# A change to a kernel

A Trainium2 kernel in raw Bass. Each change is traced through the code before it is run; then its result is given, and at the end why.

## The inputs

From the reference program:

~~~python
kernel_name = 'mk_gnn_ffn_d1_gnn_r32_80f084'
~~~

The reference program's inputs, by name, type and shape:

~~~text
x: float32 [3125, 256]
src: int32 [53125]
dst: int32 [53125]
edge_attr_16: float32 [53125, 16]
L0_gnn_ee_w1: float32 [5, 16, 256]
L0_gnn_ee_b1: float32 [5, 256]
L0_gnn_ee_w2: float32 [5, 256, 256]
L0_gnn_ee_b2: float32 [5, 256]
L0_gnn_eps: float32 [5]
L0_gnn_mlp_w1: float32 [5, 256, 512]
L0_gnn_mlp_b1: float32 [5, 512]
L0_gnn_bn1_g: float32 [5, 512]
L0_gnn_bn1_b: float32 [5, 512]
L0_gnn_mlp_w2: float32 [5, 512, 256]
L0_gnn_mlp_b2: float32 [5, 256]
L0_gnn_bn_g: float32 [5, 256]
L0_gnn_bn_b: float32 [5, 256]
L0_ffn_sW1: float32 [256, 256]
L0_ffn_sb1: float32 [256]
L0_ffn_sW2: float32 [256, 128]
L0_ffn_sb2: float32 [128]
L0_ffn_sW3: float32 [128, 256]
L0_ffn_sb3: float32 [256]
L0_ffn_eW1: float32 [4, 256, 128]
L0_ffn_eb1: float32 [4, 128]
L0_ffn_eW2: float32 [4, 128, 64]
L0_ffn_eb2: float32 [4, 64]
L0_ffn_eW3: float32 [4, 64, 256]
L0_ffn_eb3: float32 [4, 256]
L0_ffn_gW: float32 [256, 4]
L0_ffn_gb: float32 [4]
~~~

## The kernel

This version passes the check below. Parts that the changes do not touch are left out, as marked.

~~~python
import concourse.bass as bass
from concourse import mybir
from contextlib import ExitStack
F32 = mybir.dt.float32
F32R = mybir.dt.float32r
I32 = mybir.dt.int32
ALU = mybir.AluOpType
ACT = mybir.ActivationFunctionType
AX = mybir.AxisListType.X
ds = bass.ds
N, D, DE, L, E = 3125, 256, 16, 5, 53125
D2 = 2 * D
TP = 125
NT = N // TP
# ... lines 15 to 19 left out
assert NG % UN == 0 and N == NT * TP and E == EC * TP
# ... lines 21 to 23 left out
BIG = 3.0e38
CH = [(t, min(4, NT - t)) for t in range(0, NT, 4)]
NCH = len(CH)
# ... lines 27 to 32 left out
NBLK = -(-(E + TAIL) // (2 * BLK)) * 2
EP = NBLK * BLK
ATT_B = [(b, min(8, NBLK - b)) for b in range(0, NBLK, 8)]
# ... lines 36 to 38 left out
V_B1, V_G1, V_BB1, V_B2, V_G2, V_BB2, V_EPS, V_FLOOR, NV = 0, 4, 8, 12, 14, 16, 18, 19, 20
NE, EH1, EH2, SH1, SH2 = 4, 128, 64, 256, 128
class Link:
    def __init__(self, eng, sem, base=0):
        self.eng, self.sem, self.base, self.n = eng, sem, base, 0
# ... lines 44 to 47 left out
def gnn_moe_kernel(nc, x, src, dst, edge_attr, ee_w1, ee_b1, ee_w2, ee_b2, eps, mlp_w1, mlp_b1,
# ... lines 49 to 51 left out
    with ctx:
        def sb(name, shape, dt=F32):
            return ctx.enter_context(nc.sbuf_tensor(name, shape, dt))
        def sem(name):
            return ctx.enter_context(nc.semaphore(name))
# ... lines 57 to 59 left out
        table = nc.dram_tensor("node_table", [N, D], F32, kind="Internal").ap()
        h = sb("h", [128, NT, D])
        agg = sb("agg", [128, NT, D])
        u = sb("u", [128, 4, N])
        u_flat = u[:, :, :].rearrange("p f n -> p (f n)")
        agg_flat = agg[:, :, :].rearrange("p t d -> p (t d)")
        z2 = agg_flat[:, 0:2 * N].rearrange("p (f n) -> p f n", f=2)
        node_tab = u_flat[:, 0:NT * D].rearrange("p (t d) -> p t d", d=D)
        yT = u_flat[:, 0:2 * N].rearrange("p (f n) -> p f n", f=2)
        ATT_W = NBLK * Q * DE
        att_all = u_flat[:, 0:ATT_W].rearrange("p (b q w) -> p b q w", q=Q, w=DE)
# ... lines 71 to 76 stand in the diff
        ones = sb("ones", [128, 128])
        part_id = sb("part_id", [128, 1])
        w1_high = sb("w1_high", [128, 1])
        w1_low = sb("w1_low", [128, 1])
        vec_all = sb("vec_all", [128, L, NV])
# ... lines 82 to 101 left out
        def carve(*shape):
# ... lines 103 to 106 left out
            assert carve.at <= NT * D
# ... lines 108 to 116 left out
        w1_raw = sb("w1_raw", [KA, D])
        w1_h = sb("w1_h", [KA, D], F32R)
        w1_l = sb("w1_l", [KA, D], F32R)
        w1_s = sb("w1_s", [KA, D], F32R)
        w2_raw = sb("w2_raw", [128, 2, D])
        w2_h = sb("w2_h", [128, 2, D], F32R)
        w2_l = sb("w2_l", [128, 2, D], F32R)
        b2_all = sb("b2_all", [128, D])
        m1 = sb("m1", [128, 2, D2])
        m2 = sb("m2", [128, 4, D])
# ... lines 127 to 131 left out
        e_sb = sb("e_sb", [128, 4, 2, D])
        msg_h = sb("msg_h", [128, 2, 2, D], F32R)
        msg_l = sb("msg_l", [128, 2, 2, D], F32R)
        pick = sb("pick", [128, 2, 2, TP + 1], F32R)
        zT = sb("zT", [128, 2, 2, 500])
        v = sb("v", [128, 2, 4, 500])
        st1 = sb("st1", [128, 4, NCH, 6])
        st2 = sb("st2", [128, 2, NCH, 6])
        mv = sb("mv", [128, NT, 2])
        st_ln = sb("st_ln", [128, NT, 6])
        r_a, r_b, r_y, r_t, r_s, r_o = (sb(f"r{k}", [128, NT]) for k in range(6))
        sW1_s = sb("sW1_s", [128, 2, SH1])
        sW2_s = sb("sW2_s", [128, 2, SH2])
        sW3_s = sb("sW3_s", [128, D])
        eW1_s = sb("eW1_s", [128, NE, 2, EH1])
        eW2_s = sb("eW2_s", [128, NE, 2 * EH2])
        eW3_s = sb("eW3_s", [128, 2, D])
# ... lines 149 to 154 left out
        b_out = sb("b_out", [1 + NE, D])
        lg = sb("lg", [128, NT, NE])
        pr = sb("pr", [128, NT, NE])
        rk = sb("rk", [128, NE, NT])
        cmp = sb("cmp", [128, NT])
# ... lines 160 to 165 stand in the diff
        ps = ctx.enter_context(nc.psum_tensor("ps", [128, 8, 512], F32))
        edges_in, x_in, vec_in, moe_in = sem("edges_in"), sem("x_in"), sem("vec_in"), sem("moe_in")
# ... lines 168 to 174 left out
        att_here, att_again = sem("att_here"), sem("att_again")
        staged_att = [sem(f"staged_att{b}") for b in range(2)]
        scattered = [sem(f"scattered{b}") for b in range(2)]
        d_pre, d_lay, d_moe = sem("d_pre"), sem("d_lay"), sem("d_moe")
# ... lines 179 to 185 stand in the diff
        m_in = sem("m_in")
        at_in = [sem(f"at_in{b}") for b in range(UN)]
# ... lines 188 to 194 left out
        v_made, z2_mm, z2_ev, bn2_ready = sem("v_made"), sem("z2_mm"), sem("z2_ev"), sem("bn2_ready")
        zn_made, zn_tr = sem("zn_made"), sem("zn_tr")
        xr_in, y_made, y_tr, y_ev0, y_ev1 = sem("xr_in"), sem("y_made"), sem("y_tr"), sem("y_ev0"), sem("y_ev1")
        lg_mm, lg_ev, ex_ask, ex_done, w_made = (sem("lg_mm"), sem("lg_ev"), sem("ex_ask"),
# ... lines 199 to 206 stand in the diff
            link(nc.vector.tensor_tensor(t, y, y, ALU.mult))
            link(nc.vector.tensor_tensor(t, t, a, ALU.mult))
# ... lines 209 to 232 stand in the diff
            eng.wait_ge(flag_made, 1)
            return eng.value_load(unsorted[0:1, 0:1], min_val=0, max_val=E) > 0
        def load_attributes(sp, a, loaded):
            for k, (b0, nb) in enumerate(ATT_B):
                whole = min(b0 + nb, FULL)
                if a is edge_attr:
                    sp.dma_start(att_all[:, b0:whole, :, :].rearrange("p b q w -> p b (q w)"),
                                 a[b0 * BLK:whole * BLK, :].rearrange("(b p q) w -> p b (q w)", p=128, q=Q))\
                        .then_inc(loaded(k), 16)
                else:
                    for b in range(b0, whole):
                        sp.dma_start(att_all[:, b, :, :], a[b * BLK:(b + 1) * BLK, :]
                                     .rearrange("(p q) w -> p q w", q=Q)).then_inc(loaded(k), 16)
                if b0 <= FULL < b0 + nb:
# ... lines 247 to 251 left out
        def loads_of(k):
            b0, nb = ATT_B[k]
            return (1 if b0 < FULL else 0) + (2 if b0 <= FULL < b0 + nb else 0)
        def raw_of(k, half):
            b0, nb = ATT_B[k]
            b0, nb = b0 + half * nb // 2, nb // 2
            return att_all[:, b0:b0 + nb, :, :].rearrange("p b q w -> p (b q) w").unsqueeze(2)\
                .to_broadcast([128, nb * Q, 2, DE])
        def hl_of(k, half):
            return att_hl[:, k % 2, 0:ATT_B[k][1] // 2 * Q, half * 4 * DE:(half + 1) * 4 * DE]\
                .rearrange("p k (a w) -> p k a w", a=2)
        VEC_IN = 16 * (4 * 3 + 2 * 3 + 1)
        def load_edge_weights(sp, l):
# ... lines 265 to 271 left out
            sp.dma_start(b2_all[:, :], ee_b2[ds(l, 1), :].to_broadcast([128, D])).then_inc(w_in, 16)
        W_LOADS = 8
        def edge_weights_high(act, l):
            act.wait_ge(w_in, (l + 1) * 16 * W_LOADS)
            nc.scalar.copy(w1_h[:, :], w1_raw[:, :]).then_inc(w_high, 1)
            nc.scalar.copy(w2_h[:, :, :], w2_raw[:, :, :]).then_inc(w_high, 1)
        def edge_weights_low(link, dve, l):
            vc = nc.vector
            dve.wait_ge(w_high, (l + 1) * 2)
            link(vc.tensor_tensor(w1_l[:, :], w1_raw[:, :], w1_h[:, :].bitcast(F32), ALU.subtract))
            link(vc.tensor_scalar(w1_raw[:, :], w1_h[:, :].bitcast(F32), w1_high[0:KA, :], None, ALU.mult))
            link(vc.scalar_tensor_tensor(out=w1_s[:, :], in0=w1_l[:, :].bitcast(F32), scalar=w1_low[0:KA, :],
                                         in1=w1_raw[:, :], op0=ALU.mult, op1=ALU.add))
            vc.tensor_tensor(w2_l[:, :, :], w2_raw[:, :, :], w2_h[:, :, :].bitcast(F32),
                             ALU.subtract).then_inc(w_ready, 1)
        with nc.Block() as block:
            @block.sync
            def _(sp):
                sp.dma_start(dst_i, dst.rearrange("(p c) -> p c", p=TP)).then_inc(edges_in, 16)
# ... lines 291 to 299 stand in the diff
                    for f in range(k):
                        sp.dma_start(vec_all[:, :, col + f],
                                     a[:, f * 128:(f + 1) * 128].rearrange("l p -> p l")).then_inc(vec_in, 16)
                sp.dma_start(vec_all[:, :, V_EPS], eps.unsqueeze(0).to_broadcast([128, L])).then_inc(vec_in, 16)
                branch = is_unsorted(sp)
                with sp.If(branch):
# ... lines 306 to 319 left out
                    sp.dma_start(ends_d[0:E, :], rec[:, 0:ATT]).then_inc(ends_out, 16)
                    for k in range(len(ATT_B)):
# ... lines 322 to 327 stand in the diff
                moe = [(sW1_s[:, :, :], sW1.rearrange("(k p) f -> p k f", p=128)),
                       (sW2_s[:, :, :], sW2.rearrange("(k p) f -> p k f", p=128)),
# ... lines 330 to 337 left out
                for e in range(NE):
                    half = slice((e % 2) * EH2, (e % 2 + 1) * EH2)
# ... lines 340 to 345 left out
                sp.wait_ge(vec_in, VEC_IN)
                sp.wait_ge(moe_in, 16 * len(moe))
                for b in range(2):
                    sp.wait_ge(att_out[b], 32 * ((len(ATT_B) + 1 - b) // 2))
                sp.wait_ge(ends_out, 32)
            @block.gpsimd
            def _(pool):
                gp = nc.gpsimd
                gp.memset(lower[:, :], 1.0).then_inc(pool_own, 1)
                gp.memset(ones[:, :], 1.0).then_inc(pool_own, 1)
                gp.memset(ident[:, :], 0.0).then_inc(pool_own, 1)
                gp.memset(sel[:, :, :], 0.0).then_inc(pool_own, 1)
                pool.wait_ge(pool_own, 4)
                gp.affine_select(out=ident[:, :], in_=ident[:, :], compare_op=ALU.not_equal, fill=1.0,
                                 base=0, pattern=[[-1, 128]], channel_multiplier=1).then_inc(consts, 1)
                gp.affine_select(out=lower[:, :], in_=lower[:, :], compare_op=ALU.is_gt, fill=0.0,
                                 base=0, pattern=[[1, 128]], channel_multiplier=-1).then_inc(consts, 1)
                gp.affine_select(out=sel[:, :, :].rearrange("p q (r c) -> p q r c", r=2),
                                 in_=sel[:, :, :].rearrange("p q (r c) -> p q r c", r=2),
                                 compare_op=ALU.not_equal, fill=1.0, base=1,
                                 pattern=[[2, 2], [1, 2], [0, EH2]], channel_multiplier=-1).then_inc(consts, 1)
                gp.iota(iota_n[:, :], pattern=[[1, TP]], base=0, channel_multiplier=0,
                        allow_small_or_imprecise_dtypes=True).then_inc(consts, 1)
                gp.iota(part_id[:, :], pattern=[[0, 1]], base=0, channel_multiplier=1,
                        allow_small_or_imprecise_dtypes=True).then_inc(consts, 1)
                gp.iota(g_iota[:, :], pattern=[[1, NG]], base=0, channel_multiplier=0,
                        allow_small_or_imprecise_dtypes=True).then_inc(consts, 1)
                branch = is_unsorted(pool)
                with pool.If(branch):
                    def scatter(k, b, turn):
                        pool.wait_ge(staged, 3 * (k + 1))
                        pool.wait_ge(staged_att[b], 16 * turn)
                        pool.sem_inc(pool_pace)
                        for c in range(SB):
                            gp.indirect_dma_start(
                                rec, bass.IndirectOffsetOnAxis(ap=stage_ix[0:TP, b, c:c + 1], axis=0),
                                stage[0:TP, b, c, :], None).then_inc(scattered[b], 16)
                    with pool.Fori(0, NSB // 2) as i:
# ... lines 384 to 390 stand in the diff
                act.dma_start(ends_d[E:E + TAIL, :].unsqueeze(0), pad).then_inc(ends_out, 16)
                branch = is_unsorted(act)
# ... lines 393 to 407 left out
                    stage_block(NSB - 1, 0)
                with act.Else():
# ... lines 410 to 417 stand in the diff
                    if k >= 2:
                        act.wait_ge(att_tr, k - 1)
                    for half in range(2):
                        nc.scalar.copy(hl_of(k, half)[..., 0:DE].bitcast(F32R), raw_of(k, half)).then_inc(att_high, 1)
                def evacuate(k):
                    b, (b0, nb) = k % 2, ATT_B[k]
# ... lines 424 to 426 left out
                    nc.scalar.copy(att_t[b][:, 0:nb // 2 * BLK].rearrange("p (r c q) -> p r c q", c=128, q=Q),
                                   ps[:, 4 * b:4 * b + nb // 2, :].rearrange("p r (q c) -> p r c q", q=Q))\
                        .then_inc(att_ev, 1)
                    act.wait_ge(att_ev, k + 1)
                    for half in range(2):
                        start, width = (b0 + half * nb // 2) * BLK, nb // 2 * BLK
                        act.dma_start(attr_t[:, start:start + width],
                                      att_t[b][half * 64:(half + 1) * 64, 0:width]).then_inc(att_out[b], 16)
                high_part(0)
                for k in range(len(ATT_B)):
# ... lines 437 to 442 stand in the diff
                link = Link(dve, d_pre)
                vc.memset(eW2_s[:, :, :], 0.0).then_inc(zeros_made, 1)
                vc.memset(att_all[:, FULL:NBLK, :, :], 0.0).then_inc(zeros_made, 1)
                link(vc.memset(pad[:, :, SRC], 0.0))
                vc.memset(pad[:, :, DST], float(2 * N)).then_inc(zeros_made, 1)
# ... lines 448 to 457 left out
                vc.tensor_reduce(breaks[0:TP, 0:1], bucket[:, 0:EC - 1], AX, ALU.add).then_inc(d_pre, 1)
# ... lines 459 to 461 left out
                for b in range(NT):
# ... lines 463 to 465 left out
                    vc.tensor_scalar(m, dst_f, float((b + 1) * TP), 0.0, ALU.is_lt, ALU.add,
                                     accum_out=upto[0:TP, b:b + 1]).then_inc(d_pre, 1)
                dve.wait_ge(d_pre, link.n)
                link(vc.tensor_tensor(breaks[:, 0:1], breaks[:, 0:1], breaks[:, 1:2], ALU.add))
# ... lines 470 to 477 left out
                link(vc.tensor_scalar(cnt_i[:, :], cnt[:, :], float(GS - 1), None, ALU.add))
# ... lines 479 to 482 left out
                link(vc.scalar_tensor_tensor(out=slack[:, :], in0=groups[:, :], scalar=-float(GS), in1=cnt[:, :],
                                             op0=ALU.mult, op1=ALU.add))
                link(vc.tensor_scalar(slack_b[:, :], ones[0:NT, :], slack[:, 0:1], None, ALU.mult))
                dve.wait_ge(groups_summed, 1)
                link(vc.tensor_tensor(groups_end[:, :], groups[:, :], ps[0:NT, 3, 0:1], ALU.add))
# ... lines 488 to 490 left out
                link(vc.scalar_tensor_tensor(out=first_f[:, :], in0=g_iota[0:1, :], scalar=float(GS),
                                             in1=ps[0:1, 4, 0:NG], op0=ALU.mult, op1=ALU.add))
# ... lines 493 to 497 left out
                link(vc.tensor_tensor(w1_high[:, :], w1_high[:, :], w1_low[:, :], ALU.add))
                link(vc.tensor_scalar(w1_low[:, :], w1_high[:, :], -1.0, 1.0, ALU.mult, ALU.add))
                branch = is_unsorted(dve)
                with dve.If(branch):
# ... lines 502 to 505 left out
                    for b in range(1, NT):
                        chain(vc.scalar_tensor_tensor(out=bucket, in0=dst_f, scalar=float(b * TP), in1=bucket,
                                                      op0=ALU.is_ge, op1=ALU.add))
                    chain(vc.memset(offset[:, :], -1.0))
                    chain(vc.tensor_tensor(offset[0:TP, :], offset[0:TP, :], ps[0:TP, 2, 0:NT], ALU.add))
                    chain(vc.tensor_tensor(offset[0:TP, 1:NT], offset[0:TP, 1:NT], ps[0:TP, 6, 0:NT - 1], ALU.add))
                    for b in range(NT):
                        chain(vc.tensor_scalar(mask, bucket, float(b), None, ALU.is_equal))
                        chain(vc.tensor_tensor_scan(prefix, ones_c, mask, 0.0, ALU.mult, ALU.add))
                        chain(vc.tensor_scalar(prefix, prefix, offset[0:TP, b:b + 1], None, ALU.add))
# ... lines 516 to 534 stand in the diff
                pe.wait_ge(consts, 6)
                nc.tensor.matmul(ps[0:NT, 0, 0:1], tile_part[0:TP, :], ones[0:TP, 0:1], start=True, stop=True)
                nc.tensor.matmul(ps[0:1, 1, 0:1], breaks[:, 0:1], ones[:, 0:1], start=True, stop=True)
                nc.tensor.matmul(ps[:, 2, 0:NT], lower[:, :], tile_part[:, :], start=True, stop=True)
                nc.tensor.matmul(ps[:, 6, 0:NT], ones[0:TP, :], upto[0:TP, :], start=True, stop=True)\
                    .then_inc(parts_summed, 1)
                pe.wait_ge(groups_made, 1)
                nc.tensor.matmul(ps[0:NT, 3, 0:1], lower[0:NT, 0:NT], groups[:, :], start=True, stop=True)\
                    .then_inc(groups_summed, 1)
                pe.wait_ge(ended_made, 1)
                nc.tensor.matmul(ps[:, 4, 0:NG], slack_b[:, :], ended[:, :], start=True, stop=True)
                nc.tensor.matmul(ps[:, 5, 0:NG], ones[0:NT, :], ended[:, :], start=True, stop=True)\
                    .then_inc(ended_summed, 1)
                for k, (b0, nb) in enumerate(ATT_B):
                    b = k % 2
                    pe.wait_ge(att_low, 2 * k + 2)
                    if k >= 2:
                        pe.wait_ge(att_ev, k - 1)
                    for r in range(nb // 2):
                        for q in range(Q):
                            last = nc.tensor.transpose(ps[:, 4 * b + r, q * 128:(q + 1) * 128],
                                                       att_hl[:, b, r * Q + q, :], ident[:, :])
                    last.then_inc(att_tr, 1)
# ... lines 558 to 569 left out
        def make_table(engine, t0, nt):
            engine.tensor_tensor(node_tab[0:TP, t0:t0 + nt, :], h[0:TP, t0:t0 + nt, :],
                                 b2_all[0:TP, :].unsqueeze(1).to_broadcast([TP, nt, D]), ALU.add)\
# ... lines 573 to 575 left out
        with nc.Block() as block:
            @block.sync
            def _(sp):
                def load_slots(g, b):
                    first = sp.value_load(first_edge[0:1, ds(g, 1)], min_val=0, max_val=E)
                    sp.dma_start(at[0:4 * DE, b, :].bitcast(F32), attr_t[:, ds(first, GS)]).then_inc(at_in[b], 16)
                    sp.dma_start(meta[:, b, :, :].bitcast(F32), ends_d[ds(first, GS), :]
                                 .rearrange("(j p) w -> p j w", j=2)).then_inc(meta_in[b], 16)
                def store_table(chunks_before):
                    for c, (t0, nt) in enumerate(CH):
                        sp.wait_ge(tab_made, chunks_before + c + 1)
                        sp.dma_start(table.rearrange("(t p) d -> p t d", p=TP)[:, t0:t0 + nt, :],
                                     node_tab[0:TP, t0:t0 + nt, :]).then_inc(tab_out, 16)
                for b in range(UN):
                    load_slots(b, b)
                store_table(0)
                with sp.Fori(0, L) as l:
                    for k in range(2):
                        sp.dma_start(m1[:, k, :], mlp_w1[ds(l, 1), k * 128:(k + 1) * 128, :]
                                     .rearrange("a p f -> (a p) f")).then_inc(m_in, 16)
                    for k in range(4):
                        sp.dma_start(m2[:, k, :], mlp_w2[ds(l, 1), k * 128:(k + 1) * 128, :]
                                     .rearrange("a p f -> (a p) f")).then_inc(m_in, 16)
                    sp.wait_ge(w_ready, l + 1)
                    sp.sem_inc(sp_pace)
                    load_edge_weights(sp, (l + 1) % L)
                    with sp.Fori(1, NIT) as i:
                        for b in range(UN):
                            g = i * UN + b
                            sp.wait_ge(mm1, l * NG + g - (UN - 1))
                            sp.wait_ge(picked, l * NG + g - (UN - 1))
                            sp.wait_ge(msg_high, l * NG + g - (UN - 1))
                            sp.sem_inc(sp_pace)
                            load_slots(g, b)
                    sp.wait_ge(mm1, (l + 1) * NG)
                    sp.wait_ge(picked, (l + 1) * NG)
                    sp.wait_ge(msg_high, (l + 1) * NG)
                    sp.sem_inc(sp_pace)
                    for b in range(UN):
                        load_slots(b, b)
                    store_table((l + 1) * NCH)
            @block.gpsimd
            def _(pool):
                with pool.Fori(0, L) as l:
                    pool.wait_ge(tab_out, (l + 1) * 16 * NCH)
                    pool.sem_inc(pool_pace)
                    def gather(g, i, b):
                        pool.wait_ge(meta_in[b], (l * NIT + i + 1) * 16)
                        pool.wait_ge(e_out, l * NG + g + 1)
                        pool.sem_inc(pool_pace)
                        for j in range(2):
                            nc.gpsimd.indirect_dma_start(
                                e_sb[:, b % 4, j, :], None, table,
                                bass.IndirectOffsetOnAxis(ap=meta[:, b, j, SRC:SRC + 1], axis=0),
                                compute_op=ALU.add).then_inc(gathered[b % 4], 16)
                    with pool.Fori(0, NIT) as i:
                        for b in range(UN):
                            gather(i * UN + b, i, b)
                    for c, (t0, nt) in enumerate(CH):
                        pool.wait_ge(w_in, (l + 2) * 16 * W_LOADS)
                        pool.wait_ge(h_rows, (l + 1) * NT + t0 + nt)
                        make_table(nc.gpsimd, t0, nt)
            def z2_out(act, l, c):
                t0, nt = CH[c]
                n = nt * TP
                for f in range(2):
                    act.wait_ge(z2_mm, l * NCH * 2 + c * 2 + f + 1)
# ... lines 643 to 645 left out
            def _(act):
                with act.Fori(0, L) as l:
# ... lines 648 to 681 left out
                    def z_out(c):
                        n = CH[c][1] * TP
                        act.wait_ge(z_tr, l * NCH + c + 1)
                        if c >= 2:
                            act.wait_ge(u_mm, l * NCH * 4 + (c - 1) * 4)
                        nc.scalar.copy(zT[:, c % 2, 0, 0:n], ps[:, 6, 0:n]).then_inc(z_ev0, 1)
                    z_out(0)
                    for c, (t0, nt) in enumerate(CH):
                        n = nt * TP
                        if c + 1 < NCH:
                            z_out(c + 1)
                        for f in range(4):
                            act.wait_ge(u_mm, l * NCH * 4 + c * 4 + f + 1)
                            nc.scalar.activation(u[:, f, t0 * TP:t0 * TP + n], ps[:, f, 0:n], ACT.Identity,
                                                 bias=vec[:, V_B1 + f:V_B1 + f + 1]).then_inc(u_ev, 1)
                    edge_weights_high(act, l + 1)
                    sqrt_for(act, 128, 4, l * 2 + 2)
                    act.wait_ge(bn1_ready, l + 1)
                    for c, (t0, nt) in enumerate(CH):
                        n = nt * TP
                        if c >= 2:
                            act.wait_ge(z2_mm, l * NCH * 2 + (c - 1) * 2)
                        for f in range(4):
                            nc.scalar.activation(v[:, c % 2, f, 0:n], u[:, f, t0 * TP:t0 * TP + n], ACT.Relu,
                                                 bias=r_o[:, f:f + 1], scale=r_s[:, f:f + 1]).then_inc(v_made, 1)
                        if c >= 1:
                            z2_out(act, l, c - 1)
                    z2_out(act, l, NCH - 1)
                    sqrt_for(act, 128, 2, l * 2 + 3)
                    act.wait_ge(bn2_ready, l + 1)
                    for c, (t0, nt) in enumerate(CH):
                        for f in range(2):
# ... lines 714 to 719 stand in the diff
                link(nc.vector.tensor_tensor(r_t[:, 0:n], mv[:, 0:n, 0], r_s[:, 0:n], ALU.mult))
                nc.vector.tensor_tensor(r_o[:, 0:n], vec[:, v_b:v_b + n], r_t[:, 0:n], ALU.subtract)\
                    .then_inc(ready, 1)
            @block.vector
            def _(dve):
                vc = nc.vector
                for t0, nt in CH:
                    make_table(vc, t0, nt)
                with dve.Fori(0, L) as l:
                    CL = 1 + 14 + 4 + 3
                    link = Link(dve, d_lay, l * CL)
                    link(vc.tensor_copy(vec[:, :], vec_all[:, ds(l, 1), :].rearrange("p a v -> p (a v)")))
# ... lines 732 to 752 left out
                    def add_sums(g, b):
# ... lines 754 to 759 left out
                        dst_tile = agg[0:TP, ds(t, 1), :].rearrange("p a d -> p (a d)")
                        vc.tensor_tensor(dst_tile, dst_tile, ps[0:TP, 4 + b % 2, 0:D], ALU.add).then_inc(added, 1)
                    hidden_low(0, 0)
                    def step(g, i, b):
                        if has(g, 1):
                            hidden_low(g + 1, (b + 1) % 2)
                        if isinstance(g, int) and g < 3:
                            third = slice(g * NT // 3, (g + 1) * NT // 3)
                            vc.tensor_scalar(agg[0:TP, third, :], h[0:TP, third, :], vec[0:TP, V_EPS:V_EPS + 1],
# ... lines 769 to 781 left out
                    def z_out(c):
                        n = CH[c][1] * TP
                        dve.wait_ge(z_tr, l * NCH + c + 1)
                        if c >= 2:
                            dve.wait_ge(u_mm, l * NCH * 4 + (c - 1) * 4)
                        vc.tensor_copy(zT[:, c % 2, 1, 0:n], ps[:, 7, 0:n]).then_inc(z_ev1, 1)
                    z_out(0)
                    for c, (t0, nt) in enumerate(CH):
# ... lines 790 to 792 left out
                        for f in range(4):
                            dve.wait_ge(u_ev, l * NCH * 4 + c * 4 + f + 1)
                            last = vc.bn_stats(st1[:, f, c, :], u[:, f, t0 * TP:t0 * TP + n])
                    link(last)
                    dve.sem_inc(dve_pace)
# ... lines 798 to 802 left out
                    for c, (t0, nt) in enumerate(CH):
                        for f in range(2):
                            dve.wait_ge(z2_ev, l * NCH * 2 + c * 2 + f + 1)
                            last = vc.bn_stats(st2[:, f, c, :], z2[:, f, t0 * TP:(t0 + nt) * TP])
                    link(last)
                    dve.sem_inc(dve_pace)
# ... lines 809 to 812 left out
                    for t in range(NT):
# ... lines 814 to 817 left out
                        last.then_inc(h_rows, 1)
                    dve.wait_ge(h_rows, (l + 2) * NT)
                    assert link.n == CL, link.n
            @block.tensor
            def _(pe):
                with pe.Fori(0, L) as l:
                    pe.wait_ge(w_ready, l + 1)
                    pe.wait_ge(h_rows, (l + 1) * NT)
# ... lines 826 to 847 left out
                    def sums(g, b):
# ... lines 849 to 853 left out
                        for n, (j, m) in enumerate(((0, msg_h), (0, msg_l), (1, msg_h), (1, msg_l))):
                            last = nc.tensor.matmul(ps[0:TP, 4 + s, 0:D], pick[:, s, j, 0:TP], m[:, s, j, :],
# ... lines 856 to 869 left out
                    def z_transposed(c):
                        t0, nt = CH[c]
                        for half in range(2):
                            for t in range(nt):
                                last = nc.tensor.transpose(ps[:, 6 + half, t * TP:(t + 1) * TP],
                                                           agg[0:TP, t0 + t, half * 128:(half + 1) * 128],
# ... lines 876 to 878 left out
                    for c, (t0, nt) in enumerate(CH):
                        n = nt * TP
                        pe.wait_ge(z_ev0, l * NCH + c + 1)
                        pe.wait_ge(z_ev1, l * NCH + c + 1)
                        if c + 1 < NCH:
                            z_transposed(c + 1)
                        for f in range(4):
                            if c >= 1:
                                pe.wait_ge(u_ev, l * NCH * 4 + (c - 1) * 4 + f + 1)
                            for k in range(2):
                                last = nc.tensor.matmul(ps[:, f, 0:n], m1[:, k, f * 128:(f + 1) * 128],
                                                        zT[:, c % 2, k, 0:n], start=(k == 0), stop=(k == 1))
                            last.then_inc(u_mm, 1)
                    for c, (t0, nt) in enumerate(CH):
                        n = nt * TP
                        pe.wait_ge(v_made, l * NCH * 4 + c * 4 + 4)
                        if c >= 2:
                            pe.wait_ge(z2_ev, l * NCH * 2 + (c - 1) * 2)
                        for f in range(2):
# ... lines 898 to 900 left out
                            last.then_inc(z2_mm, 1)
                    for c, (t0, nt) in enumerate(CH):
                        pe.wait_ge(zn_made, l * NCH * 2 + c * 2 + 2)
                        for t in range(t0, t0 + nt):
                            if t >= 4:
                                pe.wait_ge(h_rows, (l + 1) * NT + t - 3)
# ... lines 907 to 910 left out
        with nc.Block() as block:
            @block.sync
            def _(sp):
                for b in range(UN):
                    sp.wait_ge(at_in[b], 16 * (L * NIT + 1))
# ... lines 916 to 922 stand in the diff
                                 agg[0:TP, t0:t0 + nt, :]).then_inc(out_done, 16)
                sp.wait_ge(out_done, 16 * NCH)
            def h1_of(c):
                return zT[:, c % 2, :, :]
            def e1_of(c):
                return v[:, c % 2, :, :]
            h2_all = u_flat[:, 6400:7400].rearrange("p (s n) -> p s n", s=2)
            e2_all = u_flat[:, 7400:9400].rearrange("p (s q n) -> p s q n", s=2, q=2)
            def e2_of(c):
                return e2_all[:, c % 2, :, :]
            def units(c):
                t0, nt = CH[c]
                n = nt * TP
                y = [yT[:, k, t0 * TP:t0 * TP + n] for k in range(2)]
                got = [([(sW1_s[:, k, f * 128:(f + 1) * 128], y[k]) for k in range(2)],
                        sb1_s[:, f:f + 1], h1_of(c)[:, f, 0:n]) for f in range(2)]
                got += [([(eW1_s[:, e, k, :], y[k]) for k in range(2)],
                         eb1_s[:, e:e + 1], e1_of(c)[:, e, 0:n]) for e in range(NE)]
                got += [([(sW2_s[:, k, :], h1_of(c)[:, k, 0:n]) for k in range(2)],
                         sb2_s[:, 0:1], h2_all[:, c % 2, 0:n])]
                got += [([(eW2_s[:, 2 * q + r, :], e1_of(c)[:, 2 * q + r, 0:n]) for r in range(2)],
                         eb2_s[:, q:q + 1], e2_of(c)[:, q, 0:n]) for q in range(2)]
                return got
            @block.vector
# ... lines 947 to 959 stand in the diff
                                     gb_s[0:TP, :].unsqueeze(1).to_broadcast([TP, nt, NE]), ALU.add)\
                        .then_inc(lg_ev, 1)
                dve.wait_ge(lg_ev, NCH)
                mx, sm = r_a[0:TP, 0:NT], r_s[0:TP, 0:NT]
# ... lines 964 to 967 left out
                vc.tensor_tensor(g_, g_, over(mx), ALU.subtract).then_inc(ex_ask, 1)
                dve.wait_ge(ex_done, 1)
                link(vc.tensor_reduce(sm, p_, AX, ALU.add))
# ... lines 971 to 973 left out
                for j in range(NE):
                    for k in range(j + 1, NE):
                        link(vc.tensor_tensor(cmp[0:TP, :], pr[0:TP, :, j], pr[0:TP, :, k], ALU.is_ge))
                        link(vc.tensor_tensor(rk[0:TP, k, :], rk[0:TP, k, :], cmp[0:TP, :], ALU.add))
                        link(vc.tensor_tensor(cmp[0:TP, :], pr[0:TP, :, k], pr[0:TP, :, j], ALU.is_gt))
                        link(vc.tensor_tensor(rk[0:TP, j, :], rk[0:TP, j, :], cmp[0:TP, :], ALU.add))
                link(vc.tensor_reduce(mx, p_, AX, ALU.max))
                vc.tensor_tensor(g_, p_, over(mx), ALU.subtract).then_inc(ex_ask, 1)
# ... lines 982 to 984 left out
                link(vc.tensor_reduce(sm, p_, AX, ALU.add))
                link(vc.reciprocal(sm, sm))
                link(vc.memset(w5[0:TP, :, 0:1], 1.0))
                vc.tensor_tensor(w5[0:TP, :, 1:1 + NE], p_, over(sm), ALU.mult).then_inc(w_made, 1)
                nd = 0
                for c, (t0, nt) in enumerate(CH):
# ... lines 991 to 1000 left out
                    for t in range(t0, t0 + nt):
                        nd += 1
# ... lines 1003 to 1011 stand in the diff
                for c, (t0, nt) in enumerate(CH):
                    n = nt * TP
                    act.wait_ge(y_tr, c + 1)
                    nc.scalar.copy(yT[:, 0, t0 * TP:t0 * TP + n], ps[:, 2 * (c % 2), 0:n]).then_inc(y_ev0, 1)
                for k in range(2):
                    act.wait_ge(ex_ask, k + 1)
                    nc.scalar.activation(pr[0:TP, :, :], lg[0:TP, :, :], ACT.Exp).then_inc(ex_done, 1)
                na = 0
                for c, (t0, nt) in enumerate(CH):
                    if c >= 2:
                        act.wait_ge(out_made, CH[c - 1][0])
                    for _, bias, where in units(c):
                        na += 1
                        act.wait_ge(a_mm, na)
                        nc.scalar.activation(where, ps[:, (na - 1) % 4, 0:nt * TP], ACT.Relu, bias=bias)\
# ... lines 1027 to 1035 stand in the diff
                    for half in range(2):
                        for t in range(nt):
                            last = nc.tensor.transpose(ps[:, 2 * (c % 2) + half, t * TP:(t + 1) * TP],
# ... lines 1039 to 1044 stand in the diff
                        pe.wait_ge(lg_ev, c - 1)
                    for t in range(nt):
                        for k in range(2):
                            last = nc.tensor.matmul(ps[0:TP, 4 + c % 2, t * NE:(t + 1) * NE],
# ... lines 1049 to 1055 stand in the diff
                    if nd >= 4:
                        s, value = readers[nd - 4]
# ... lines 1058 to 1061 left out
                for c, (t0, nt) in enumerate(CH):
                    readers += [(d_ev, 3 * c + k + 1) for k in range(3)]
                    readers += [(out_made, t + 1) for t in range(t0, t0 + nt)]
                for c, (t0, nt) in enumerate(CH):
                    n = nt * TP
                    for k, (terms, _, _) in enumerate(units(c)):
# ... lines 1068 to 1071 left out
                        if na >= 4:
                            pe.wait_ge(a_ev, na - 3)
                        for m, (w, r) in enumerate(terms):
                            last = nc.tensor.matmul(ps[:, na % 4, 0:n], w, r, start=(m == 0),
# ... lines 1076 to 1082 stand in the diff
                                                           w5[0:TP, t0 + t, :], ident[0:TP, 0:TP])
                            last.then_inc(d_mm, 1)
# ... lines 1085 to 1091 left out
                    for t in range(nt):
                        cols = slice(t * TP, (t + 1) * TP)
# ... lines 1094 to 1097 left out
                        for m, (w, r) in enumerate(terms):
                            last = nc.tensor.matmul(ps[0:TP, b, 0:D], w, r, start=(m == 0), stop=(m == 3))
# ... lines 1100 to 1120 left out
~~~

## The check

Each version is built for the chip and then run in the instruction-level simulator with its race detector on. The run must end, and the outputs must be finite and agree with the reference within bounds. A version can fail by a data race, a semaphore race, a deadlock, NaN or inf, wrong values, a read of memory that it has not written, or a refusal by the build. The simulator fills memory that was never written with NaN and refuses most reads of bytes that still belong to an earlier tile.

## Change 1, to the kernel above

~~~diff
--- before.py
+++ after.py
@@ -71,6 +71,8 @@
         scratch = [u_flat[0:TP, ATT_W + k * EC:ATT_W + (k + 1) * EC] for k in range(10)]
         dst_f, bucket, mask, prefix, rank, part, ones_c = scratch[:7]
         src_i, dst_i, place_i = (a.bitcast(I32) for a in scratch[7:])
+        x_rest = u_flat[:, NT * D:]
+        XT = (4 * N - NT * D) // D
         ident = sb("ident", [128, 128])
         iota_n = sb("iota_n", [128, TP])
         lower = sb("lower", [128, 128])
@@ -160,6 +162,9 @@
         w5 = sb("w5", [128, NT, 1 + NE])
         sel = sb("sel", [1 + NE, 2, 128])
         wT = sb("wT", [1 + NE, 2, 500])
+        x_parts = [(x_rest[0:TP, 0:XT * D].rearrange("p (t d) -> p t d", d=D), slice(0, XT)),
+                   (zT[0:TP, :, :, :].rearrange("p s a c -> p (s a c)")[:, 0:(NT - XT) * D]
+                    .rearrange("p (t d) -> p t d", d=D), slice(XT, NT))]
         att_t = [e_sb[:, :, :, :].rearrange("p a b c -> p (a b c)"),
                  v[:, :, :, :].rearrange("p a b c -> p (a b c)")]
         pad = v[0:1, :, :, :].rearrange("p a b c -> p (a b c)")[:, 2048:2048 + 2 * TAIL]            .rearrange("p (n w) -> p n w", w=2)
@@ -179,7 +184,7 @@
         att_loaded = [sem(f"att_loaded{k}") for k in range(len(ATT_B))]
         att_high, att_low, att_tr, att_ev = sem("att_high"), sem("att_low"), sem("att_tr"), sem("att_ev")
         att_out = [sem(f"att_out{b}") for b in range(2)]
-        sqrt_ask, sqrt_done, norm_ready = sem("sqrt_ask"), sem("sqrt_done"), sem("norm_ready")
+        sqrt_ask, sqrt_done = sem("sqrt_ask"), sem("sqrt_done")
         agg_set = sem("agg_set")
         h_rows, tab_made, tab_out = sem("h_rows"), sem("tab_made"), sem("tab_out")
         w_in, w_high, w_ready = sem("w_in"), sem("w_high"), sem("w_ready")
@@ -199,8 +204,8 @@
                                                  sem("ex_done"), sem("w_made"))
         a_mm, a_ev, d_mm, d_ev = sem("a_mm"), sem("a_ev"), sem("d_mm"), sem("d_ev")
         out_made, out_done = sem("out_made"), sem("out_done")
-        def rsqrt(link, dve, var, rows, n, asked):
-            a, b, y, t = (r[0:rows, 0:n] for r in (r_a, r_b, r_y, r_t))
+        def rsqrt(link, dve, var, rows, n, asked, c0=0):
+            a, b, y, t = (r[0:rows, c0:c0 + n] for r in (r_a, r_b, r_y, r_t))
             link(nc.vector.tensor_scalar(a, var, EPS, None, ALU.add))
             nc.vector.reciprocal(b, a).then_inc(sqrt_ask, 1)
             dve.wait_ge(sqrt_done, asked)
@@ -209,24 +214,23 @@
             link(nc.vector.tensor_scalar(t, t, -0.5, 1.5, ALU.mult, ALU.add))
             link(nc.vector.tensor_tensor(y, y, t, ALU.mult))
             return y
-        def sqrt_for(act, rows, n, asked):
+        def sqrt_for(act, rows, n, asked, c0=0):
             act.wait_ge(sqrt_ask, asked)
-            nc.scalar.activation(r_y[0:rows, 0:n], r_b[0:rows, 0:n], ACT.Sqrt).then_inc(sqrt_done, 1)
-        def norm_stats(link, dve, a, asked, ready):
-            for t in range(NT):
+            nc.scalar.activation(r_y[0:rows, c0:c0 + n], r_b[0:rows, c0:c0 + n], ACT.Sqrt).then_inc(sqrt_done, 1)
+        def norm_stats(link, a, t0, nt):
+            for t in range(t0, t0 + nt):
                 nc.vector.bn_stats(st_ln[0:TP, t, :], a[0:TP, t, :]).then_inc(link.sem, 1)
-            link.n += NT
+            link.n += nt
+        def norm_scales(link, dve, t0, nt, asked):
             dve.wait_ge(link.sem, link.base + link.n)
-            for t in range(NT):
+            for t in range(t0, t0 + nt):
                 nc.vector.bn_aggr(mv[0:TP, t, :], st_ln[0:TP, t, :]).then_inc(link.sem, 1)
-            link.n += NT
+            link.n += nt
             dve.wait_ge(link.sem, link.base + link.n)
-            rsqrt(link, dve, mv[0:TP, :, 1], TP, NT, asked)
-            dve.sem_inc(ready)
-        def norm_apply(pool, a, o, nth, ready, made):
-            pool.wait_ge(ready, nth)
-            for t in range(NT):
-                nc.gpsimd.tensor_scalar(o[0:TP, t, :], a[0:TP, t, :], mv[0:TP, t, 0:1], r_y[0:TP, t:t + 1],
+            rsqrt(link, dve, mv[0:TP, t0:t0 + nt, 1], TP, nt, asked, t0)
+        def norm_apply(a, o, t0, nt, made):
+            for t in range(t0, t0 + nt):
+                nc.vector.tensor_scalar(o[0:TP, t, :], a[0:TP, t, :], mv[0:TP, t, 0:1], r_y[0:TP, t:t + 1],
                                         ALU.subtract, ALU.mult).then_inc(made, 1)
         ctx.enter_context(nc.allow_non_contiguous_dma(reason="small vectors and slot records"))
         def is_unsorted(eng):
@@ -291,9 +295,9 @@
                 sp.dma_start(dst_next[0:TP - 1, :], dst[EC:E].rearrange("(p c) -> p c", c=EC)[:, 0:1])\
                     .then_inc(edges_in, 16)
                 sp.dma_start(src_i, src.rearrange("(p c) -> p c", p=TP)).then_inc(edges_in, 16)
-                sp.dma_start(h[0:TP, :, :], x.rearrange("(t p) d -> p t d", p=TP)).then_inc(x_in, 16)
                 sp.wait_ge(zeros_made, 3)
                 load_attributes(sp, edge_attr, lambda k: att_loaded[k])
+                sp.dma_start(h[0:TP, :, :], x.rearrange("(t p) d -> p t d", p=TP)).then_inc(x_in, 16)
                 load_edge_weights(sp, 0)
                 for col, k, a in ((V_B1, 4, mlp_b1), (V_G1, 4, bn1_g), (V_BB1, 4, bn1_b),
                                   (V_B2, 2, mlp_b2), (V_G2, 2, bn_g), (V_BB2, 2, bn_b)):
@@ -322,6 +326,9 @@
                         sp.wait_ge(att_loaded[k], 16 * loads_of(k))
                     load_attributes(sp, rec[:, ATT:RW], lambda k: att_again)
                     sp.wait_ge(att_again, 16 * (FULL + 2))
+                for k in range(len(ATT_B)):
+                    sp.wait_ge(att_loaded[k], 16 * loads_of(k))
+                    sp.sem_inc(att_here)
                 for k in range(len(ATT_B)):
                     sp.wait_ge(att_loaded[k], 16 * loads_of(k))
                     sp.sem_inc(att_here)
@@ -384,7 +391,6 @@
                         scatter(2 * i, 0, i + 1)
                         scatter(2 * i + 1, 1, i + 1)
                     scatter(NSB - 1, 0, NSB // 2 + 1)
-                norm_apply(pool, h, h, 1, norm_ready, h_rows)
             @block.scalar
             def _(act):
                 act.wait_ge(zeros_made, 3)
@@ -410,8 +416,6 @@
                     act.wait_ge(ends_made, 2)
                     act.dma_start(ends_d[0:E, :].rearrange("(p c) w -> p c w", p=TP), ends[0:TP, :, :])\
                         .then_inc(ends_out, 16)
-                edge_weights_high(act, 0)
-                sqrt_for(act, TP, NT, 1)
                 def high_part(k):
                     b0, nb = ATT_B[k]
                     act.wait_ge(att_here, k + 1)
@@ -437,6 +441,9 @@
                     if k + 1 < len(ATT_B):
                         high_part(k + 1)
                     evacuate(k)
+                    if k == NCH:
+                        sqrt_for(act, TP, NT, 1)
+                edge_weights_high(act, 0)
             @block.vector
             def _(dve):
                 vc = nc.vector
@@ -516,19 +523,27 @@
                         chain(vc.tensor_tensor(part, mask, prefix, ALU.mult))
                         chain(vc.tensor_tensor(rank, rank, part, ALU.add))
                     vc.tensor_copy(place_i, rank).then_inc(places_made, 1)
-                dve.wait_ge(vec_in, VEC_IN)
-                link(vc.tensor_scalar(vec_all[:, :, V_EPS], vec_all[:, :, V_EPS], 1.0, None, ALU.add))
-                link(vc.memset(vec_all[:, :, V_FLOOR], 0.0))
-                link(vc.memset(vec_all[:, L - 1:L, V_FLOOR], -BIG))
-                edge_weights_low(link, dve, 0)
-                dve.wait_ge(x_in, 16)
-                norm_stats(link, dve, h, 1, norm_ready)
-                for k, (b0, nb) in enumerate(ATT_B):
+                def low_parts(k):
                     for half in range(2):
                         dve.wait_ge(att_high, 2 * k + half + 1)
                         hl = hl_of(k, half)
                         vc.tensor_tensor(hl[..., DE:2 * DE], raw_of(k, half), hl[..., 0:DE], ALU.subtract)\
                             .then_inc(att_low, 1)
+                for k in range(len(ATT_B)):
+                    low_parts(k)
+                    if k == 1:
+                        dve.wait_ge(x_in, 16)
+                    if 1 <= k <= NCH:
+                        norm_stats(link, h, *CH[k - 1])
+                    if k == NCH:
+                        norm_scales(link, dve, 0, NT, 1)
+                for c in CH:
+                    norm_apply(h, h, *c, h_rows)
+                edge_weights_low(link, dve, 0)
+                dve.wait_ge(vec_in, VEC_IN)
+                link(vc.tensor_scalar(vec_all[:, :, V_EPS], vec_all[:, :, V_EPS], 1.0, None, ALU.add))
+                link(vc.memset(vec_all[:, :, V_FLOOR], 0.0))
+                link(vc.memset(vec_all[:, L - 1:L, V_FLOOR], -BIG))
             @block.tensor
             def _(pe):
                 pe.wait_ge(parts_made, 2)
@@ -714,6 +729,10 @@
                             a = z2[:, f, t0 * TP:(t0 + nt) * TP]
                             nc.scalar.activation(a, a, ACT.Identity, bias=r_o[:, f:f + 1],
                                                  scale=r_s[:, f:f + 1]).then_inc(zn_made, 1)
+                act.wait_ge(v_made, L * NCH * 4)
+                act.wait_ge(z2_mm, L * NCH * 2)
+                for rows, tiles in x_parts:
+                    act.dma_start(rows, x.rearrange("(t p) d -> p t d", p=TP)[:, tiles, :]).then_inc(xr_in, 16)
             def bn_affine(link, dve, n, v_g, v_b, asked, ready):
                 y = rsqrt(link, dve, mv[:, 0:n, 1], 128, n, asked)
                 link(nc.vector.tensor_tensor(r_s[:, 0:n], y, vec[:, v_g:v_g + n], ALU.mult))
@@ -916,7 +935,6 @@
                     sp.wait_ge(meta_in[b], 16 * (L * NIT + 1))
                 sp.wait_ge(w_in, 16 * W_LOADS * (L + 1))
                 sp.wait_ge(tab_out, 16 * NCH * (L + 1))
-                sp.dma_start(node_tab[0:TP, :, :], x.rearrange("(t p) d -> p t d", p=TP)).then_inc(xr_in, 16)
                 for c, (t0, nt) in enumerate(CH):
                     sp.wait_ge(out_made, t0 + nt)
                     sp.dma_start(out.rearrange("(t p) d -> p t d", p=TP)[:, t0:t0 + nt, :],
@@ -947,13 +965,25 @@
             def _(dve):
                 vc = nc.vector
                 link = Link(dve, d_moe)
-                dve.wait_ge(xr_in, 16)
-                link(vc.tensor_tensor(h[0:TP, :, :], h[0:TP, :, :], node_tab[0:TP, :, :], ALU.add))
-                norm_stats(link, dve, h, 2 * L + 2, norm_ready)
+                dve.wait_ge(xr_in, 32)
+                for rows, tiles in x_parts:
+                    link(vc.tensor_tensor(h[0:TP, tiles, :], h[0:TP, tiles, :], rows, ALU.add))
+                for c in CH:
+                    norm_stats(link, h, *c)
+                norm_scales(link, dve, 0, NT, 2 * L + 2)
+                def y_out(c):
+                    t0, nt = CH[c]
+                    dve.wait_ge(y_tr, c + 1)
+                    vc.tensor_copy(yT[:, 1, t0 * TP:(t0 + nt) * TP], ps[:, 2 * (c % 2) + 1, 0:nt * TP])\
+                        .then_inc(y_ev1, 1)
+                norm_apply(h, agg, *CH[0], y_made)
+                norm_apply(h, agg, *CH[1], y_made)
+                y_out(0)
                 for c, (t0, nt) in enumerate(CH):
-                    n = nt * TP
-                    dve.wait_ge(y_tr, c + 1)
-                    vc.tensor_copy(yT[:, 1, t0 * TP:t0 * TP + n], ps[:, 2 * (c % 2) + 1, 0:n]).then_inc(y_ev1, 1)
+                    if c + 2 < NCH:
+                        norm_apply(h, agg, *CH[c + 2], y_made)
+                    if c + 1 < NCH:
+                        y_out(c + 1)
                     dve.wait_ge(lg_mm, c + 1)
                     vc.tensor_tensor(lg[0:TP, t0:t0 + nt, :],
                                      ps[0:TP, 4 + c % 2, 0:nt * NE].rearrange("p (t e) -> p t e", e=NE),
@@ -1003,9 +1033,6 @@
                         dve.wait_ge(d_mm, nd)
                         vc.tensor_tensor(agg[0:TP, t, :], ps[0:TP, 4 + (nd - 1) % 4, 0:D], h[0:TP, t, :],
                                          ALU.add).then_inc(out_made, 1)
-            @block.gpsimd
-            def _(pool):
-                norm_apply(pool, h, agg, 2, norm_ready, y_made)
             @block.scalar
             def _(act):
                 sqrt_for(act, TP, NT, 2 * L + 2)
@@ -1027,9 +1054,9 @@
                             .then_inc(a_ev, 1)
             @block.tensor
             def _(pe):
-                pe.wait_ge(y_made, NT)
-                for c, (t0, nt) in enumerate(CH):
-                    n = nt * TP
+                def y_transposed(c):
+                    t0, nt = CH[c]
+                    pe.wait_ge(y_made, t0 + nt)
                     if c >= 2:
                         pe.wait_ge(y_ev0, c - 1)
                         pe.wait_ge(y_ev1, c - 1)
@@ -1039,6 +1066,11 @@
                                                        agg[0:TP, t0 + t, half * 128:(half + 1) * 128],
                                                        ident[0:TP, 0:TP])
                     last.then_inc(y_tr, 1)
+                y_transposed(0)
+                for c, (t0, nt) in enumerate(CH):
+                    n = nt * TP
+                    if c + 1 < NCH:
+                        y_transposed(c + 1)
                     pe.wait_ge(y_ev0, c + 1)
                     pe.wait_ge(y_ev1, c + 1)
                     if c >= 2:
@@ -1049,7 +1081,6 @@
                                                     yT[:, k, (t0 + t) * TP:(t0 + t + 1) * TP], gW_s[:, k, :],
                                                     start=(k == 0), stop=(k == 1))
                     last.then_inc(lg_mm, 1)
-                pe.wait_ge(w_made, 1)
                 na, nd = 0, 0
                 def bank_d():
                     nonlocal nd
@@ -1076,7 +1107,9 @@
                                                     stop=(m == len(terms) - 1))
                         last.then_inc(a_mm, 1)
                         na += 1
-                        if k == 1:
+                        if k == len(units(c)) - 1:
+                            if c == 0:
+                                pe.wait_ge(w_made, 1)
                             b = bank_d()
                             for t in range(nt):
                                 last = nc.tensor.transpose(ps[0:1 + NE, b, t * TP:(t + 1) * TP],
~~~

### Trace

1. Hunks in order.
- `x_rest`, `XT`: a view of `u_flat` from column 6400.
- `x_parts`: that view plus part of `zT`.
- `norm_ready` is removed.
- `rsqrt`, `sqrt_for`: column offset `c0` on r_a, r_b, r_y, r_t.
- `norm_stats` is split, and `norm_apply` moves from gpsimd to vector.
- sync: the load of x into `h` moves behind `zeros_made` and the attribute loads.
- sync: a second loop over `att_here`.
- gpsimd: the first-block `norm_apply` is gone.
- scalar: `edge_weights_high(act, 0)` goes last, and `sqrt_for` runs at k == NCH.
- vector: low parts are interleaved with the statistics, then the applies, then weights and vec_all.
- scalar, second block: two DMAs of x on `xr_in`.
- sync, third block: the DMA of x into `node_tab` is gone.
- vector, third block: waits `xr_in` 32, then staggered `norm_apply` and `y_out`.
- gpsimd, third block: removed.
- tensor: `y_transposed` is pipelined; `w_made` moves to c == 0; the `k == 1` branch becomes the last unit.

2. Sizes of the x views. NT = 25, D = 256 and 4N = 12500, so the rest is 6100 columns and XT = 23. The first part covers columns 6400 to 12287. The second holds 2 tiles, 512 of the 2000 columns of zT per partition. Slices 0:23 and 23:25 cover all 25 tiles, so shapes and bounds hold.

3. Does the doubled `att_here` loop release something early? The first added trip k waits `att_loaded[k]`, then increments, so value k+1 appears only after chunk k landed. In the unsorted case both loops stand after `sp.wait_ge(att_again, ...)`. The second loop only raises the value beyond what the printed `act.wait_ge(att_here, k + 1)` asks. All increments come from one queue in order, so it is redundant and harmless.

4. First block, scalar against vector. CH has 7 chunks, so NCH = 7. E = 53125 needs at least 104 blocks of 512 (the transposes fill 4 x 128 columns of a bank), so ATT_B has at least 13 entries and k = 7 exists. At k = 7 vector finishes `low_parts(7)`, takes statistics of CH[6], runs `bn_aggr`, increments `sqrt_ask` and waits `sqrt_done` 1. Scalar at k = 7 runs `high_part(8)` (needs att_tr 7) and `evacuate(7)` (att_tr 8). Tensor needs att_low 16 for that, which vector has already given. Then `sqrt_for` runs. No cycle there.

5. End of the first block. Vector waits w_high 2 only after all low parts, and scalar reaches `edge_weights_high` only after all evacuations. Those need low parts already issued. At k = 1 vector waits x_in, whose DMA sync issues with no dependence on low parts. Statistics k = 1..7 take CH[0]..CH[6], all 25 tiles. `dve.wait_ge(link.sem, link.base + link.n)` stands before bn_aggr and again before rsqrt. Rsqrt's last operations go through `link`, as a same-engine read of a fresh scalar needs a wait or an explicit drain. The applies add 25 to h_rows, the starting value the second block expects. The gpsimd operation becomes a vector `tensor_scalar` with two fp32 [P,1] scalars, legal on SBUF.

6. Second block, scalar's DMAs into u columns 6400 onward and zT. The readers of u are the v activations, closed by `act.wait_ge(v_made, L * NCH * 4)` = 140. The bn_stats readers are closed through `bn1_ready`. The readers of zT are the tensor matmuls, and scalar has waited every `u_mm` value. Matmuls complete in program order, and z2_mm 70 comes later still. Node table columns 0..6399 are outside the destination. These writes are ordered.

7. Third block, later overwriters of those bytes. `h2_all` (6400:7400), `e2_all` and h1 in zT are written by scalar after `a_mm`. That follows the y transposes, which follow `y_made`, which follows the linked adds reading x_parts. Closed by the chain starting at `dve.wait_ge(xr_in, 32)`.

8. The removed DMA into `node_tab` carried an ordering, so what depended on it? Before, sync did `sp.wait_ge(tab_out, 16 * NCH * (L + 1))` = 672, then loaded x into node_tab with xr_in. Vector waited xr_in, then came y_made, y_tr and the writes of yT. Every write to yT was thereby after the final table stores. Now the x loads come from scalar in the second block, whose waits are v_made and z2_mm only. Who else waits for tab_out 672?

9. Last trip l = 4 of the second block. Gpsimd waits `tab_out` at (l + 1) * 112 = 560 at its top. Later, tiles are added to `node_tab` by `make_table`, and `store_table((l + 1) * NCH)` = store_table(35) issues seven more DMAs reading `node_tab[0:TP, t0:t0 + nt, :]`. Their seven increments of 16 lift tab_out to 672. Sync issues them and leaves the block. No later printed trip of gpsimd waits for 672.

10. Does the end of the block order those reads? Third-block sync still waits for at_in, meta_in, w_in and tab_out left over from the second block, so their completion is evidently not taken as given at the block's end. The Trainium skill's DMA page ("DMA: Bandwidth & Descriptors") says the ordering available to an author is the completion semaphore; issue on a queue gives none. The builder's end-of-block behaviour toward DMAs is not printed.

11. The bytes. node_tab is u_flat columns 0..6399 on partitions 0..124. yT is columns 0..6249 on 128 partitions. Scalar writes `yT[:, 0, t0 * TP:...]` after `y_tr`, and vector writes `yT[:, 1, ...]` in `y_out(0)`. For c = 0 these are columns 0..499 and 3125..3624, lying in table tiles 0-1 and 12-14. The stores of CH[0] and CH[3] read those. Is there any path from tab_out 672 to these writes? Vector waits xr_in, d_moe, sqrt_done and y_tr; scalar waits sqrt_ask and y_tr; tensor waits y_made. Sync's tab_out wait feeds only its own output stores and increments nothing the others wait for. The path is gone, and a DMA read of node_tab and an engine write of yT are unordered.

12. Tensor pipeline in the third block. `y_transposed(c + 1)` needs y_ev of chunk c-1 and y_made of chunk c+1. Vector has applied chunks 0 and 1 before y_out(0), and chunk c+2 before y_out(c+1). At c = 6 nothing is left to apply, and tensor waits y_ev 7 before the units reuse banks 0-3. No cycle, no bank clash.

13. The moved `w_made` wait. Units of c = 0 write banks 0..3, already evacuated. `bank_d` uses banks 4..7 after w_made, which follows every lg_ev. Scalar does both Exp passes before units, and neither depends on units. The bank_d sequence is unchanged. Waits in lines 1068 to 1071 and 1085 to 1091 are left out and are not judged.

14. Weighing. The arithmetic, the redundant att_here loop and the new pipelines hold. The one fault is the lost ordering between the last table stores and yT. Values would probably still be right, since the norm takes long, but a race detector would be expected to report the unordered pair when yT is first written. The remaining doubt is whether the block's end counts as waiting for DMAs.

Verdict before the run: it fails with a data race (chance of passing: 22 in 100).

### Result

The version failed with a data race.

~~~text
RaceCondition: Single-core race (core 0)
WRITE(u) without proper synchronization with prior op READ(u) that updates tab_out to 624, but this WRITE only waited on tab_out >= 560. The prior op is SDMA packets on HWDGE queue of SP (qSPDynamicHW) engines 0,1,2,3,4 (#2516 on engine 0).
Prior Instruction I-2293 :  SP DMACopy wait:S[tab_made]>=R[SP_tmp_2290] out=[dt.float32@node_table_set+384000:[[256, 125], [32000, 4], [1, 256]]] in=[dt.float32@u_set+3072:[[12500, 125], [256, 4], [1, 256]]] queue=qSPDynamicHW mode=Copy oob_is_err=True cce_op=AluOpType.bypass single_packet=False ant_dge_precooked=True  update:S[tab_out]+=16
Current Instruction I-5854 : DVE TensorCopy wait:S[y_tr]>=1 out=[dt.float32@u_set+3125:[[12500, 128], [1, 500]]] in=[dt.float32@ps_set+512:[[4096, 128], [1, 500]]]  update:S[y_ev1]++1
~~~

## Trying a fix

Steps 8 to 11 found it: 624 is 560 + 4 * 16, the store of CH[3], whose u offset 3072 is tile 12; `y_out(0)` writes from 3125. A wait for 672 at the head of vector's third block restores the removed path, before `h` is rewritten, and reaches scalar through `y_made` and `y_tr`.

~~~diff
--- before.py
+++ after.py
@@ -966,4 +966,5 @@
                 vc = nc.vector
                 link = Link(dve, d_moe)
+                dve.wait_ge(tab_out, 16 * NCH * (L + 1))
                 dve.wait_ge(xr_in, 32)
                 for rows, tiles in x_parts:
~~~

All six rounds of seven stores give 6 * 7 * 16 = 672, so the wait counts every read of `node_tab`. Vector's copies follow it in program order, and scalar's follow `y_made` and `y_tr`. The stores depend on nothing in the third block, so no cycle arises. The remaining risk is a second fault in the later third block, where the message stopped the run; the printed bank and buffer waits there appear complete, with some lines left out. Chance of passing: 86 in 100.

The patched version passed the check.

The run confirms that the single wait for 672 cures the fault: it orders both engines' `yT` writes behind the last table stores. Scalar's loads of x remain in the second block; a chip was not tried. The wait also holds back the adds into `h` and the statistics, which touch no byte of `node_tab`; before the change they stood behind the same count. Waiting before `y_out(0)` and before scalar's copies would be narrower; that was not run. Other hunks were not tested alone.

## Why change 1 failed

The rule comes from the DMA page of the Trainium skill: the order an author has from a DMA is its completion semaphore at the full count, so an engine may rewrite bytes that a DMA reads behind such a wait, its own or one that reaches it through other semaphores. Before the change, sync's wait for `tab_out`, its load of x and vector's wait on `xr_in` formed that path.

On a chip the order is missing too. The overwrite could spoil only what the store sends to `node_table`, though, and no printed gather follows the last store. `yT` itself stays intact, so by the printed code the output is not harmed; not run.

The trace in hindsight. The forecast before the run was right. Steps 8, 9 and 11 decided it. The failing run settles the doubt of steps 10 and 14: the end of the block did not count as a wait for these DMAs. The patched version's pass bears out that this lost order was the one fault the check met.

Step 14's "Values would probably still be right, since the norm takes long" gives a guess about time as its ground. The printed code gives a firmer one: no printed gather follows the last table stores.

Step 4's "(att_tr 8)" rests on left-out lines of `evacuate`, and its block size of 512 is inferred. Step 13 leaves the left-out waits unjudged.

To carry over. When a load is moved to another queue or block, list every wait that stood before it and every later overwrite that its semaphore ordered, above all where views such as `node_tab` and `yT` share bytes.
